# A change to a kernel

A Trainium2 kernel in raw Bass. Each change is traced through the code before it is run; then its result is given, and at the end why.

## The inputs

From the reference program:

~~~python
kernel_name = 'mk_decoder_postln_d2_seqx_r4_792e1f'
~~~

The reference program's inputs, by name, type and shape:

~~~text
x: float32 [8, 256, 256]
ctx_768: float32 [8, 256, 192]
L0_attn_W_qkv: float32 [256, 768]
L0_attn_b_qkv: float32 [768]
L0_attn_W_vconv: float32 [256, 3]
L0_xattn_Wv: float32 [128, 256]
L0_xattn_bv: float32 [128]
L0_xattn_Wt: float32 [128, 192]
L0_xattn_bt: float32 [128]
L0_ffn_w1_w: float32 [1024, 256]
L0_ffn_w1_s: float32 [1024]
L0_ffn_w2_w: float32 [1024, 256]
L0_ffn_w2_s: float32 [1024]
L0_ffn_h1_w: float32 [1024, 1024]
L0_ffn_h1_s: float32 [1024]
L0_ffn_h2_w: float32 [1024, 1024]
L0_ffn_h2_s: float32 [1024]
L0_ffn_w3_w: float32 [256, 1024]
L0_ffn_w3_s: float32 [256]
L1_attn_Wqkv: float32 [768, 256]
L1_attn_bqkv: float32 [768]
L1_attn_Wout: float32 [256, 256]
L1_attn_bout: float32 [256]
L1_attn_proj: float32 [16, 16, 64]
L1_xattn_Wq: float32 [256, 256]
L1_xattn_bq: float32 [256]
L1_xattn_Wk: float32 [192, 256]
L1_xattn_bk: float32 [256]
L1_xattn_Wv: float32 [192, 256]
L1_xattn_bv: float32 [256]
L1_xattn_Wo: float32 [256, 256]
L1_xattn_bo: float32 [256]
L1_ffn_gate_w: float32 [256, 8]
L1_ffn_w1: float32 [8, 256, 1024]
L1_ffn_b1: float32 [8, 1024]
L1_ffn_w2: float32 [8, 1024, 256]
L1_ffn_b2: float32 [8, 256]
~~~

## The kernel

This version passes the check below. Parts that the changes do not touch are left out, as marked.

~~~python
from contextlib import ExitStack
import numpy as np
import concourse.bass as bass
from concourse import mybir
F32 = mybir.dt.float32
F32R = mybir.dt.float32r
U32 = mybir.dt.uint32
ALU = mybir.AluOpType
ACT = mybir.ActivationFunctionType
AX = mybir.AxisListType
P = 128
B, S, D = 8, 256, 256
DC = 192
TT = S // P
NT = B * TT
KC = D // P
CK = DC // 2
HID = 1024
FC = HID // P
NH, DH, M = 16, 16, 64
NE = 8
SB = 512
# ... lines 23 to 28 left out
VW = 34
VH = 3
NVT = -(-NH // VH)
CW = 1024
TOPK = 2
BT = 256
XPB = B * S // BT
NBK = (TOPK * B * S - NE) // BT + NE
NONE = 1 << 20
class Engine:
    def __init__(self, sem):
        self.sem, self.count, self.queue = sem, 0, []
    def do(self, instruction, after=(), signal=None):
        if signal is None:
            self.count += 1
            signal = (self.sem, 1, self.count)
        self.queue.append((list(after), instruction, signal))
        return (signal[0], signal[2])
    def quiet(self, instruction, after=()):
        self.queue.append((list(after), instruction, None))
    def last(self):
        return (self.sem, self.count)
    def play(self, eng):
        seen = {}
        for after, instruction, signal in self.queue:
            for sem, value in after:
                if value > seen.get(id(sem), 0):
                    eng.wait_ge(sem, value)
# ... lines 57 to 60 left out
class Turns:
    def __init__(self, buffers, after=()):
        self.free = [(b, list(after)) for b in buffers]
    def take(self):
        return self.free.pop(0)
    def give(self, buffer, readers):
        self.free.append((buffer, list(readers)))
def build(nc, a, out):
# ... lines 69 to 72 left out
    with ctx:
        def sem(name):
            return ctx.enter_context(nc.semaphore(name))
        def sb(name, shape, dt=F32, scope=ctx, side="left"):
            return scope.enter_context(nc.sbuf_tensor(name, shape, dt, side=side))
# ... lines 78 to 80 left out
        banks = Turns([ctx.enter_context(nc.psum_tensor(f"bank{i}", [P, 512], F32)) for i in range(8)])
        loads = {}
        def load(name, dst, src, after=()):
            if name not in loads:
                loads[name] = [sem(f"l_{name}"), 0]
            loads[name][1] += 16
# ... lines 87 to 104 stand in the diff
                n = src.shape[0]
                fn = lambda e, dst=dst, src=src, n=n: e.transpose(dst, src, ident[0:n, 0:n])
                if i < len(parts) - 1:
                    pe.quiet(fn, after if i == 0 else ())
                else:
                    tok = pe.do(fn, after if i == 0 else ())
            return tok
        def act_do(o, i, func, after=(), **kw):
            return act.do(lambda e: e.activation(o, i, func, **kw), after)
        def tt(eng, o, x, y, op, after=()):
            return eng.do(lambda e: e.tensor_tensor(o, x, y, op), after)
        def ts(eng, o, x, s1, s2, op0, op1=None, after=()):
            if op1 is None:
                return eng.do(lambda e: e.tensor_scalar(o, x, s1, s2, op0), after)
            return eng.do(lambda e: e.tensor_scalar(o, x, s1, s2, op0, op1), after)
        def stt(o, x, s, y, op0, op1, after=(), **kw):
            return dve.do(lambda e: e.scalar_tensor_tensor(out=o, in0=x, scalar=s, in1=y, op0=op0, op1=op1, **kw),
                          after)
        def copy(eng, o, i, after=()):
            return eng.do(lambda e: e.tensor_copy(o, i), after)
        def f(ap):
            return ap.bitcast(F32)
# ... lines 127 to 140 left out
        def split_pool(hi, lo, x, after):
            t_hi = ts(pool, hi, x, 1.0, 0.0, ALU.mult, ALU.add, after=after)
            t_lo = tt(pool, lo, x, f(hi), ALU.subtract, [t_hi])
            return [t_hi, t_lo]
        def fence():
            return [x.last() for x in (pe, act, dve, pool)]
        x_tok = sb("x_tok", [P, NT, D])
        ident = sb("ident", [P, P])
        ones = sb("ones", [P, P])
        ln_stats = sb("ln_stats", [P, 2, TT, 6])
        ln_mv = sb("ln_mv", [P, 2, TT, 2])
        ln_rstd = sb("ln_rstd", [P, 2, TT])
# ... lines 153 to 157 left out
        before = sb("before", [P, P])
# ... lines 159 to 168 left out
        ctx_t = Turns([[sb(f"ctx_{n}{i}", [CK, 2, S], F32R, mid) for n in ("hi", "lo")] for i in range(2)])
        x_rows = nc.dram_tensor("x_rows", (B * S, D), F32, kind="Internal").ap()
        y_rows = nc.dram_tensor("y_rows", (TOPK * B * S, D), F32, kind="Internal").ap()
# ... lines 172 to 179 left out
            return buf[:, c, b * S:(b + 1) * S]
        def xt_tile(b, t):
            c0 = b * S + t * P
            return [(xt_hi[:, c, c0:c0 + P], xt_lo[:, c, c0:c0 + P]) for c in range(KC)]
# ... lines 184 to 205 stand in the diff
            t_tr = transposes(bank, [(bank[:, c * S + t * P:c * S + (t + 1) * P],
                                      x_tok[:, b * TT + t, c * P:(c + 1) * P])
                                     for c in range(KC) for t in range(TT)], [t_x, t_const, *free])
            hi = xt_hi[:, :, b * S:(b + 1) * S]
            lo = xt_lo[:, :, b * S:(b + 1) * S]
            done = split_bank(hi, lo, bank[:, :].rearrange("p (c t) -> p c t", c=KC), [t_tr, *xt_readers])
# ... lines 212 to 214 left out
        def weights(split, hi, lo, source, after=()):
# ... lines 216 to 223 left out
        def at(round_, gen):
            plan.append((round_, len(plan), gen))
# ... lines 226 to 237 left out
        wqkv = [sb(f"wqkv_{n}", [P, KC, 3 * D], F32R, early) for n in ("hi", "lo")]
# ... lines 239 to 261 left out
        qa = [[sb(f"qa_{n}{i}", [P, KC, S], F32R, early) for n in ("hi", "lo")] for i in range(2)]
        ka = [[sb(f"ka_{n}{i}", [P, KC, S], F32R, early) for n in ("hi", "lo")] for i in range(2)]
# ... lines 264 to 267 left out
        ctok_t = Turns([[sb(f"ctok_{n}{i}", [P, TT, D], F32R, early) for n in ("hi", "lo")] for i in range(2)])
        sm_t = Turns([sb(f"scoreA{i}", [P, 3 * P], F32, early) for i in range(2)])
        pa_t = Turns([sb(f"probA{i}", [P, 3 * P], F32, early) for i in range(2)])
        pta_t = Turns([[sb(f"probTA_{n}{i}", [P, 3 * P], F32R, early) for n in ("hi", "lo")] for i in range(2)])
# ... lines 272 to 381 left out
        wv_b = [sb(f"bwv_{n}", [P, KC, P], F32R, early) for n in ("hi", "lo")]
        wt_b = [sb(f"bwt_{n}", [CK, 2, P], F32R, early) for n in ("hi", "lo")]
# ... lines 384 to 400 left out
        vt_t = Turns([[sb(f"vt_{n}{i}", [P, 2, S], F32R, early) for n in ("hi", "lo")] for i in range(4)])
# ... lines 402 to 479 left out
        wraw_t = Turns([(i, sb(f"wraw{i}", [P, CW], F32, late, "right")) for i in range(3)], t_early)
        wpiece_t = Turns([[sb(f"wpiece_{n}{i}", [P, CW], F32R, late, "right") for n in ("hi", "lo")] for i in range(3)], t_early)
        hid = [[sb(f"hid{i}_{n}", [P, FC, SB], F32R, late, "right") for n in ("hi", "lo")] for i in range(2)]
        hf_t = Turns([sb(f"hf{i}", [P, SB], F32, late, "right") for i in range(2)], t_early)
        sg_t = Turns([sb(f"sg{i}", [P, SB], F32, late, "right") for i in range(2)], t_early)
# ... lines 485 to 495 left out
        def ffn():
# ... lines 497 to 504 left out
            for s in range(NSB):
# ... lines 506 to 568 left out
                for bi, b in enumerate(seqs):
# ... lines 570 to 582 left out
                    for t in range(TT):
                        t_y = tt(dve, r[:, t, :], bank[:, t * D:(t + 1) * D], s3b[:, :], ALU.mult,
                                 [t_mm, *t_scl, *r_free])
                    banks.give(bank, [t_y])
                    t_r = tt(dve, r[:, :, :], r[:, :, :], x_tok[:, b * TT:(b + 1) * TT, :], ALU.add,
                             [t_y, *x_ready[b]])
                    yield from layernorm(b, r, [t_r], [t_mm])
                for (wh, wl), _ in halves:
                    wpiece_t.give((wh, wl), [t_mm])
                hid_readers[0] = [t_mm]
        at(0, ffn())
        run()
        late.close()
# ... lines 596 to 627 stand in the diff
            for i, bank in enumerate(accs):
                t_e = act_do(acc_sb[:, 2 * i:2 * i + 2, :], bank[:, :].rearrange("p (j s) -> p j s", j=2),
                             ACT.Identity, [t_acc, *s_free])
                banks.give(bank, [t_e])
                toks.append(t_e)
# ... lines 633 to 663 stand in the diff
                                     for c in range(KC) for t in range(TT)], [t_ct, *free])
            ctok2_t.give(ctok, [t_tr])
            (ch, cl), ct_free = cT_t.take()
            t_cs = split_bank(ch[:, :, :], cl[:, :, :], bank[:, :].rearrange("p (c s) -> p c s", c=KC),
                              [t_tr, *ct_free])
# ... lines 669 to 671 left out
            for t in range(TT):
                t_y = product(bank[:, t * D:(t + 1) * D],
# ... lines 674 to 689 left out
        sbd = lambda name, shape, dt=F32: sb(name, shape, dt, dpart, "right")
# ... lines 691 to 707 left out
        state_d = {}
        def prelude_d(b):
            ((qh, ql), (kh, kl)), qk_free = qk_t.take()
            need = [*xt_ready[b], *t_dw, *t_db]
            toks = []
            for which, (hi, lo) in enumerate(((qh, ql), (kh, kl))):
                bank, free = banks.take()
                for c in range(KC):
                    col = (which * KC + c) * P
                    t_mm = product(bank[:, c * S:(c + 1) * S],
                                   [((dw[0][:, k, col:col + P], dw[1][:, k, col:col + P]),
                                     (xt(xt_hi, b, k), xt(xt_lo, b, k))) for k in range(KC)], [*need, *free])
                reads = split_biased([(hi[:, c, :], lo[:, c, :], bank[:, c * S:(c + 1) * S],
                                       dbias[:, which * KC + c:which * KC + c + 1]) for c in range(KC)],
# ... lines 722 to 728 stand in the diff
                               [(sh, (dw[0][:, k, 2 * D:3 * D], dw[1][:, k, 2 * D:3 * D]))
                                for k, sh in enumerate(xt_tile(b, t))], free)
            vf, vf_free = vf_t.take()
            for t in range(TT):
                t_vf = tt(dve, vf[:, t, :], bank[:, t * D:(t + 1) * D], dbv[:, :], ALU.add, [t_mm, *vf_free, *t_late])
            banks.give(bank, [t_vf])
            xb, xb_free = xb_t.take()
# ... lines 736 to 750 stand in the diff
            pair_bufs, f_free = feat_t.take()
            feat_hi, feat_lo = pair_bufs
            (qfh, kfh), (qfl, kfl) = ((x[:, 0, :], x[:, 1, :]) for x in pair_bufs)
            bank, free = banks.take()
            for w, (hi, lo) in enumerate((st["q"], st["k"])):
                t_f = product(bank[:, w * S:(w + 1) * S],
                              [((proj[0][:, j, :], proj[1][:, j, :]), (hi[:, c, :], lo[:, c, :]))],
                              [*st["qk_ready"], *t_dp, *free])
# ... lines 759 to 761 left out
            t_hi = act_do(feat_hi[:, :, :], both, ACT.Relu, [t_f, *f_free])
# ... lines 763 to 782 left out
            for g, ((ah, al), awm, t_h) in enumerate(aws):
                t_l = tt(dve, al[:, :], awm[:, :], f(ah[:, :]), ALU.subtract, [t_h])
                awm_t.give(awm, [t_h, t_l])
                aws[g] = ((ah, al), [t_h, t_l])
            yield
            if j == 0:
                st["accs"] = [banks.take() for _ in range(3)]
            for g in range(2):
                h = 2 * j + g
                (ah, al), ready = aws[g]
# ... lines 793 to 800 stand in the diff
            first_of_tile = h % VH == 0
            last_of_tile = h % VH == VH - 1 or h == NH - 1
            terms = [(t, w, cols) for t, hi, lo, cols in parts for w in (lo, hi)]
# ... lines 804 to 827 stand in the diff
        epart = ExitStack()
        sbe = lambda name, shape, dt=F32: sb(name, shape, dt, epart, "right")
        NS4 = 4
# ... lines 831 to 851 left out
        scale_e = float(DH) ** -0.5
        state_e = {}
        def prelude_e(b):
# ... lines 855 to 859 left out
            for half in range(2):
# ... lines 861 to 868 left out
                for j in range(2):
                    n = 2 * half + j
                    t_m = act_do(qm[:, j, :], bank[:, j * S:(j + 1) * S], ACT.Identity, [t_mm, *t_eb, *m_free],
                                 scale=low_rows[:, 0:1], bias=ebias[:, 2 * NS4 + n:2 * NS4 + n + 1])
                for j in range(2):
                    n = 2 * half + j
                    t_q = stt(qs[:, n, :], bank[:, j * S:(j + 1) * S], ebias[:, n:n + 1], f(qm[:, j, :]),
                              ALU.add, ALU.subtract, [t_m, *q_free])
                toks = [t_m, t_q]
# ... lines 878 to 885 stand in the diff
                    n = 2 * half + j
                    t_mm = product(bank[:, j * S:(j + 1) * S],
                                   [((ek[0][:, k, n * P:(n + 1) * P], ek[1][:, k, n * P:(n + 1) * P]),
                                     (cxh[:, k, :], cxl[:, k, :])) for k in range(2)], [*t_cx, *free])
                toks = split_biased([(kh[:, n, :], kl[:, n, :], bank[:, (n % 2) * S:(n % 2 + 1) * S],
                                      ebias[:, NS4 + n:NS4 + n + 1]) for n in (2 * half, 2 * half + 1)],
# ... lines 892 to 898 stand in the diff
                               [((cxh[:, k, t * P:(t + 1) * P], cxl[:, k, t * P:(t + 1) * P]),
                                 (ev[0][:, k, :], ev[1][:, k, :])) for k in range(2)], free)
            ctx_t.give((cxh, cxl), [t_mm])
            vf, vf_free = vf_t.take()
            for t in range(TT):
                t_vf = tt(dve, vf[:, t, :], bank[:, t * D:(t + 1) * D], ebv[:, :], ALU.add, [t_mm, *t_eb, *vf_free])
            banks.give(bank, [t_vf])
            xb, xb_free = xb_t.take()
# ... lines 907 to 913 stand in the diff
            qs, (kh, kl) = st["q"], st["k"]
            bank, free = banks.take()
            for t in range(TT):
                o = bank[:, t * S:(t + 1) * S]
                q = qs[rows, n, t * P:(t + 1) * P]
                t_s = matmuls([(o, q, kl[rows, n, :]), (o, q, kh[rows, n, :])], [*st["qk_ready"], *free])
            if h == NH - 1:
                qs_t.give(qs, [t_s])
                ks_t.give((kh, kl), [t_s])
            sc, sc_free = se_t.take()
            small, sm_free = sme_t.take()
# ... lines 925 to 939 stand in the diff
            bank, free = banks.take()
            t_t = transposes(bank, [(bank[:, kt * S + t * P:kt * S + (t + 1) * P], pr[:, t, kt * P:(kt + 1) * P])
                                    for kt in range(TT) for t in range(TT)], [t_p, *free])
            pe_t.give(pr, [t_t])
            (ph, pl), pt_free = pte_t.take()
            both = bank[:, :].rearrange("p (k s) -> p k s", k=TT)
            t_hi = act_do(ph[:, :, :], both, ACT.Identity, [t_t, *pt_free])
            yield
            ready = [t_hi, tt(dve, pl[:, :, :], both, f(ph[:, :, :]), ALU.subtract, [t_hi])]
            banks.give(bank, ready)
            yield
            if h == 0:
# ... lines 952 to 959 stand in the diff
        ridx_t = Turns([(sbe(f"ridx{i}", [P, TT, NE], U32), sbe(f"slot{i}", [P, TT, TOPK], U32)) for i in range(2)],
                       t_d)
        t_seen = [t_rt[-1]]
        t_codes, t_rows = [], []
        def route(b):
            t_store = sp.do(lambda e: e.dma_start(
                x_rows[b * S:(b + 1) * S, :].rearrange("(t p) d -> p t d", p=P), x_tok[:, b * TT:(b + 1) * TT, :]),
# ... lines 967 to 969 left out
            t_x = tt(pool, xtf[:, :, :], f(xt_hi[:, :, b * S:(b + 1) * S]), f(xt_lo[:, :, b * S:(b + 1) * S]), ALU.add,
# ... lines 971 to 1048 left out
            xs = x_tok[:, b * TT:(b + 1) * TT, :]
            t_a = tt(dve, xs, bank[:, :].rearrange("p (t d) -> p t d", t=TT), xs, ALU.add,
                     [t_b, t_store, *x_ready[b], *xt_ready[b]])
            banks.give(bank, [t_a])
            x_ready[b] = [t_a]
        def finish_e(b):
# ... lines 1055 to 1066 stand in the diff
        mid.close()
        t_e = fence()
        fpart = ExitStack()
# ... lines 1070 to 1084 stand in the diff
        past = sbf("past", [P, NE])
        expert_of = sbf("expert_of", [P, NBK])
        row_stats = sbf("row_stats", [P, 4])
        row_i = sbf("row_i", [P, 1], U32)
        wrow_i = sbf("wrow_i", [P, NBK], U32)
        block_codes = sbf("block_codes", [NBK, BT], U32)
        block_codes_f = sbf("block_codes_f", [NBK, BT])
# ... lines 1092 to 1101 left out
        bank, free = banks.take()
# ... lines 1103 to 1110 left out
        t_p = ts(dve, past[:, :], ends[:, :], row_no[:, 0:1], None, ALU.is_le, after=[t_n])
        t_p = dve.do(lambda e: e.tensor_reduce(row_stats[:, 0:1], past[:, :], AX.X, ALU.add), [t_p])
        t_p = tt(dve, past[:, :], past[:, :], ends[:, :], ALU.mult, [t_p])
        t_p = dve.do(lambda e: e.tensor_reduce(row_stats[:, 1:2], past[:, :], AX.X, ALU.max), [t_p])
        t_p = stt(row_stats[:, 2:3], row_stats[:, 0:1], float(XPB), row_no[:, :], ALU.mult, ALU.add, [t_p])
        t_p = tt(dve, row_stats[:, 2:3], row_stats[:, 2:3], row_stats[:, 1:2], ALU.subtract, [t_p])
        t_p = ts(dve, row_i[:, :], row_stats[:, 2:3], float(NE * XPB), None, ALU.min, after=[t_p])
# ... lines 1118 to 1120 left out
        for i in range(1, NE - 1):
            t_w = stt(expert_of[:, :], block_no[:, :], ends[:, i:i + 1], expert_of[:, :], ALU.is_ge, ALU.add, [t_w])
        t_w = ts(dve, wrow_i[:, :], expert_of[:, :], float(P), row_no[:, 0:1], ALU.mult, ALU.add, after=[t_w])
        raws = {}
        def gather_weights(j):
            (i, raw1), free1 = w1r_t.take()
            (i2, raw2), free2 = w2r_t.take()
            t_1 = gather(f"w1raw{i}", raw1[:, :], a["F_w1"], wrow_i[:, j:j + 1], [t_w, *free1])
# ... lines 1129 to 1135 stand in the diff
                                for t in range(BR)], [t_c, *free])
        t_c = copy(dve, code_f[:, :], bank[:, 0:BR * NBK], [t_t])
        banks.give(bank, [t_c])
        t_slot = copy(dve, slot_i[:, :], code_f[:, :], [t_c])
        t_f = ts(dve, token_f[:, :], code_f[:, :], float(B * S), float(-B * S), ALU.is_ge, ALU.mult, after=[t_c])
        t_f = tt(dve, token_f[:, :], token_f[:, :], code_f[:, :], ALU.add, [t_f])
        t_tok = ts(dve, token_i[:, :], token_f[:, :], float(B * S - 1), None, ALU.min, after=[t_f])
        xgs, xgTs, split_ws, ybanks = {}, {}, {}, {}
        t_y_rows = []
        def gather_x(j):
            (i, xg), free = xg_t.take()
            for t in range(BR):
                t_g = gather(f"xg{i}", xg[:, t, :], x_rows, token_i[:, t * NBK + j:t * NBK + j + 1],
                             [t_tok, *t_rows, *free])
            xgs[j] = (i, xg, t_g)
        def block_x(j):
            i, xg, t_g = xgs.pop(j)
            bank, free = banks.take()
            t_tr = transposes(bank, [(bank[:, c * BT + t * P:c * BT + (t + 1) * P], xg[:, t, c * P:(c + 1) * P])
                                     for c in range(KC) for t in range(BR)], [t_g, *free])
            xg_t.give((i, xg), [t_tr])
            (xh, xl), x_free = xg_split_t.take()
            toks = split_bank(xh[:, :, :], xl[:, :, :], bank[:, :].rearrange("p (c t) -> p c t", c=KC),
                              [t_tr, *x_free])
            banks.give(bank, toks)
# ... lines 1161 to 1196 stand in the diff
                t_g = act_do(gf[:, u * BT:(u + 1) * BT], bank[:, u * BT:(u + 1) * BT], ACT.Gelu, [t_mm, *gf_free],
                             bias=bias)
            banks.give(bank, [t_g])
# ... lines 1200 to 1211 stand in the diff
            ybank, free = ybanks[j]
            for u in range(PAIR):
                fc = q * PAIR + u
                for t in range(BR):
                    o = ybank[:, t * D:(t + 1) * D]
# ... lines 1217 to 1236 stand in the diff
                    ysb[:, t, :], None, bounds_check=TOPK * B * S - 1, oob_is_err=False),
                    [t_s, t_slot], signal_for(f"y_rows{n}"))
# ... lines 1239 to 1265 stand in the diff
                                        x_tok[:, b * TT:(b + 1) * TT, :]), x_ready[b], (out_sem, 16, stored[0]))
        stored = [0]
        for b in range(B):
            at(b, combine(b))
# ... lines 1270 to 1272 left out
        def _(e):
            pe.play(e)
        @block.scalar
        def _(e):
            act.play(e)
        @block.vector
        def _(e):
            dve.play(e)
        @block.gpsimd
        def _(e):
            pool.play(e)
        @block.sync
        def _(e):
            sp.play(e)
# ... lines 1287 to 1293 stand in the diff
    g = {k: np.asarray(v) for k, v in inputs.items()}
    def rows(w, n=P):
        return w.reshape(w.shape[0] // n, n, *w.shape[1:]).swapaxes(0, 1)
    def cols(v):
        return v.reshape(-1, P).T
    def wide(v):
        return np.broadcast_to(v, (P, v.shape[0]))
# ... lines 1301 to 1303 left out
    tri = np.tril(np.ones((P, P), np.float32))
    L0, L1 = "L0_", "L1_"
    w12 = np.stack([g[L0 + "ffn_w1_w"].T.reshape(KC, P, 4, 2, P), g[L0 + "ffn_w2_w"].T.reshape(KC, P, 4, 2, P)])
    w12 = w12.transpose(3, 2, 0, 4, 1, 5).reshape(4, P, CW)
    square = [g[L0 + f"ffn_{n}_w"].T.reshape(FC, P, FC, P).transpose(2, 1, 0, 3).reshape(FC, P, CW) for n in ("h1", "h2")]
    w3 = g[L0 + "ffn_w3_w"].T.reshape(2, 4, P, D).transpose(0, 2, 1, 3).reshape(2, P, CW)
    proj = np.zeros((P, NH // 2, 2, M), np.float32)
# ... lines 1311 to 1316 stand in the diff
        .astype(np.float32),
        "mask_d": np.concatenate([tri.T, np.ones((P, P), np.float32), tri.T], 1),
        "low_rows": (np.arange(P) % 32 >= 16).astype(np.float32)[:, None],
        "iota8": np.broadcast_to(np.arange(NE, dtype=np.float32), (P, NE)),
        "x": rows(g["x"].reshape(B * S, D)),
        "xT": rows(g["x"].reshape(B * S, D).T),
        "ctxT": rows(g["ctx_768"].reshape(B * S, DC).T, CK),
# ... lines 1324 to 1339 left out
        "E_wk": rows(slots(g[L1 + "xattn_Wk"]), CK),
        "E_b": np.concatenate([cols(slots(g[L1 + "xattn_bq"])), cols(slots(g[L1 + "xattn_bk"]))], 1),
        "E_wv": rows(g[L1 + "xattn_Wv"], CK),
        "E_bv": wide(g[L1 + "xattn_bv"]),
        "E_wo": rows(g[L1 + "xattn_Wo"]),
        "E_bo": wide(g[L1 + "xattn_bo"]),
        "gate_w": rows(g[L1 + "ffn_gate_w"]),
# ... lines 1347 to 1352 stand in the diff
        "row_no": np.arange(P, dtype=np.float32)[:, None],
        "F_b2": g[L1 + "ffn_b2"],
    }
    nc = _bacc.Bacc("TRN2", target_bir_lowering=False, num_devices=1)
    arrays = {f"in_{k}": np.ascontiguousarray(v) for k, v in laid.items()}
# ... lines 1358 to 1363 left out
~~~

## The check

Each version is built for the chip and then run in the instruction-level simulator with its race detector on. The run must end, and the outputs must be finite and agree with the reference within bounds. A version can fail by a data race, a semaphore race, a deadlock, NaN or inf, wrong values, a read of memory that it has not written, or a refusal by the build. The simulator fills memory that was never written with NaN and refuses most reads of bytes that still belong to an earlier tile.

## Change 1, to the kernel above

~~~diff
--- before.py
+++ after.py
@@ -87,18 +87,19 @@
             return sp.do(lambda e: e.dma_start(dst, src), after, (loads[name][0], 16, loads[name][1]))
         def matmuls(terms, after=()):
             n = len(terms)
-            for i, (o, st, mv) in enumerate(terms):
+            for i, (o, st, mv, *own) in enumerate(terms):
                 def mm(e, o=o, st=st, mv=mv, i=i):
                     return e.matmul(o, st, mv, start=(i == 0), stop=(i == n - 1))
+                need = [*(after if i == 0 else ()), *(own[0] if own else ())]
                 if i < n - 1:
-                    pe.quiet(mm, after if i == 0 else ())
+                    pe.quiet(mm, need)
                 else:
-                    tok = pe.do(mm, after if i == 0 else ())
+                    tok = pe.do(mm, need)
             return tok
         def product(o, pairs, after=()):
             terms = []
-            for (sh, sl), (mh, ml) in pairs:
-                terms += [(o, sl, mh), (o, sh, ml), (o, sh, mh)]
+            for (sh, sl), (mh, ml), *own in pairs:
+                terms += [(o, sl, mh, *own), (o, sh, ml), (o, sh, mh)]
             return matmuls(terms, after)
         def transposes(bank, parts, after=()):
             for i, (dst, src) in enumerate(parts):
@@ -184,22 +185,29 @@
         x_ready = [None] * B
         xt_ready = [None] * B
         ln_turn = [0]
+        ln_readers = [[], []]
         def layernorm(b, r, r_ready, xt_readers, last=False):
             i = ln_turn[0] % 2
             ln_turn[0] += 1
             for t in range(TT):
                 t_st = dve.do(lambda e, t=t: e.bn_stats(ln_stats[:, i, t, :], r[:, t, :]), r_ready if t == 0 else ())
             for t in range(TT):
-                t_mv = dve.do(lambda e, t=t: e.bn_aggr(ln_mv[:, i, t, :], ln_stats[:, i, t, :]), [t_st])
+                t_mv = dve.do(lambda e, t=t: e.bn_aggr(ln_mv[:, i, t, :], ln_stats[:, i, t, :]),
+                              [t_st, *ln_readers[i]])
             t_ve = ts(dve, ln_rstd[:, i, :], ln_mv[:, i, :, 1], EPS_LN, None, ALU.add, after=[t_mv])
             t_rs = tt(pool, ln_rstd[:, i, :], ln_rstd[:, i, :], minus_half[:, 0:TT], ALU.pow, [t_ve, t_const])
             yield
+            if last:
+                t_s = stt(ln_mv[:, i, :, 0], ln_mv[:, i, :, 0], -1.0, ln_rstd[:, i, :], ALU.mult, ALU.mult, [t_rs])
+                for t in range(TT):
+                    t_x = act_do(x_tok[:, b * TT + t, :], r[:, t, :], ACT.Identity, [t_s],
+                                 scale=ln_rstd[:, i, t:t + 1], bias=ln_mv[:, i, t, 0:1])
+                x_ready[b] = ln_readers[i] = [t_x]
+                return
             for t in range(TT):
                 t_x = ts(dve, x_tok[:, b * TT + t, :], r[:, t, :], ln_mv[:, i, t, 0:1], ln_rstd[:, i, t:t + 1],
                          ALU.subtract, ALU.mult, after=[t_rs])
             x_ready[b] = [t_x]
-            if last:
-                return
             r_bufs.give(r, [t_x])
             yield
             bank, free = banks.take()
@@ -596,32 +604,33 @@
         t_late = fence()
         part = ExitStack()
         sbp = lambda name, shape, dt=F32, scope=part, side="left": sb(name, shape, dt, scope, side)
-        vpad2_t = Turns([sbp(f"vheads{i}", [P, TT, NH, P], F32R) for i in range(1)])
+        v_heads = sbp("v_heads", [P, TT, NH, P], F32R)
         acc_sb_t = Turns([sbp(f"accT{i}", [P, NVT, S]) for i in range(1)])
         ctok2_t = Turns([sbp(f"ctxtok{i}", [P, TT, D]) for i in range(2)])
-        sum_t = Turns([sbp(f"csum{i}", [P, NH, DH]) for i in range(2)])
         rin_t = Turns([sbp(f"crin{i}", [P, NH]) for i in range(2)])
         cT_t = Turns([[sbp(f"ctxT_{n}{i}", [P, KC, S], F32R) for n in ("hi", "lo")] for i in range(1)])
-        vf_t = Turns([sbp(f"vf{i}", [P, TT, D]) for i in range(1)])
+        join = sbp("join", [P, VH * (DH + 1)])
+        t_join = load("join", join[:, :], a["join"], t_late)
+        vf_t = Turns([sbp(f"vf{i}", [P, TT, D]) for i in range(2)])
         xb_t = Turns([sbp(f"xb{i}", [P, TT, D]) for i in range(2)])
-        t_vheads = []
-        for v, _ in vpad2_t.free:
-            t_z = pool.do(lambda e, v=v: e.memset(f(v[:, :, :, :]), 0.0), t_late)
-            for g in range(VH):
-                heads = v[:, :, g::VH, g * VW + 2 * DH:g * VW + 2 * DH + 1]
-                t_z = pool.do(lambda e, heads=heads: e.memset(f(heads), 1.0), [t_z])
-            t_vheads.append(t_z)
-        def place_values(v, vf, after):
-            toks = []
-            for g in range(VH):
-                nh = len(range(g, NH, VH))
-                for t in range(TT):
-                    src = vf[:, t, :].rearrange("p (h d) -> p h d", h=NH)[:, g::VH, :]
-                    hi = v[:, t, g::VH, g * VW:g * VW + DH]
-                    lo = v[:, t, g::VH, g * VW + DH:g * VW + 2 * DH]
-                    t_hi = copy(dve, hi, src, after)
-                    toks.append(tt(dve, lo, src, f(hi), ALU.subtract, [t_hi]))
-            return toks
+        t_z = pool.do(lambda e: e.memset(f(v_heads[:, :, :, :]), 0.0), t_late)
+        for g in range(VH):
+            heads = v_heads[:, :, g::VH, g * VW + 2 * DH:g * VW + 2 * DH + 1]
+            t_z = pool.do(lambda e, heads=heads: e.memset(f(heads), 1.0), [t_z])
+        v_readers = [[t_z] for _ in range(NVT)]
+        def place(state, b, i):
+            st = state[b]
+            n = min(VH, NH - i * VH)
+            step = P + VW if n > 1 else P
+            cols = v_heads[:, :, :, :].rearrange("p t h c -> p t (h c)")[:, :, i * VH * P:i * VH * P + n * step]
+            cols = cols.rearrange("p t (h c) -> p t h c", h=n)
+            hi, lo = cols[:, :, :, 0:DH], cols[:, :, :, DH:2 * DH]
+            src = st["vf"][:, :, i * VH * DH:(i * VH + n) * DH].rearrange("p t (h d) -> p t h d", h=n)
+            st["v_ready"][i] = split_pool(hi, lo, src, [st["t_vf"], *v_readers[i]])
+            if i == NVT - 1:
+                vf_t.give(st["vf"], [pool.last()])
+            return
+            yield
         def finish_heads(b, accs, t_acc, delta, wo, t_wo, xb, t_xb, xt_readers, then=None):
             acc_sb, s_free = acc_sb_t.take()
             toks = []
@@ -633,31 +642,21 @@
             yield
             ctok, c_free = ctok2_t.take()
             for t in range(TT):
-                csum, cs_free = sum_t.take()
                 rin, ri_free = rin_t.take()
-                h0 = 0
-                for tiles in ((0, 1, 2), (3, 4, 5)):
-                    nh = min(NH, (tiles[-1] + 1) * VH) - tiles[0] * VH
-                    bank, free = banks.take()
-                    parts = []
-                    for j, tile in enumerate(tiles):
-                        rows = VW * min(VH, NH - tile * VH)
-                        parts.append((bank[:, j * VH * VW:j * VH * VW + rows], acc_sb[0:rows, tile, t * P:(t + 1) * P]))
-                    t_tr = transposes(bank, parts, [*toks, *free])
-                    view = bank[:, 0:nh * VW].rearrange("p (h w) -> p h w", w=VW)
-                    hi_lo = view[:, :, 0:2 * DH].rearrange("p h (two d) -> p h d two", two=2)
-                    t_sum = dve.do(lambda e, csum=csum, h0=h0, nh=nh, hi_lo=hi_lo: e.tensor_reduce(
-                        csum[:, h0:h0 + nh, :], hi_lo, AX.X, ALU.add), [t_tr, *cs_free])
-                    t_den = ts(dve, rin[:, h0:h0 + nh], view[:, :, 2 * DH], delta, None, ALU.add,
-                               after=[t_tr, *ri_free])
-                    banks.give(bank, [t_sum, t_den])
-                    h0 += nh
+                bank, free = banks.take()
+                for i in range(NVT):
+                    n = min(VH, NH - i * VH)
+                    c0 = i * VH * (DH + 1)
+                    t_g = matmuls([(bank[:, c0:c0 + n * (DH + 1)], acc_sb[0:n * VW, i, t * P:(t + 1) * P],
+                                    join[0:n * VW, 0:n * (DH + 1)])], [*toks, t_join, *free])
+                view = bank[:, 0:NH * (DH + 1)].rearrange("p (h w) -> p h w", h=NH)
+                t_den = ts(dve, rin[:, :], view[:, :, DH], delta, None, ALU.add, after=[t_g, *ri_free])
                 t_ri = dve.do(lambda e, rin=rin: e.reciprocal(rin[:, :], rin[:, :]), [t_den])
-                t_ct = tt(dve, ctok[:, t, :].rearrange("p (h d) -> p h d", h=NH), csum[:, :, :],
-                          rin[:, :, None].to_broadcast([P, NH, DH]), ALU.mult, [t_ri, t_sum, *c_free])
-                sum_t.give(csum, [t_ct])
+                t_ct = tt(dve, ctok[:, t, :].rearrange("p (h d) -> p h d", h=NH), view[:, :, 0:DH],
+                          rin[:, :, None].to_broadcast([P, NH, DH]), ALU.mult, [t_ri, *c_free])
+                banks.give(bank, [t_ct])
                 rin_t.give(rin, [t_ct])
-            acc_sb_t.give(acc_sb, [t_tr])
+            acc_sb_t.give(acc_sb, [t_g])
             yield
             bank, free = banks.take()
             t_tr = transposes(bank, [(bank[:, c * S + t * P:c * S + (t + 1) * P], ctok[:, t, c * P:(c + 1) * P])
@@ -722,7 +721,7 @@
                                      [t_mm, *t_db, *qk_free])
                 banks.give(bank, reads)
                 toks += reads
-            yield
+                yield
             bank, free = banks.take()
             for t in range(TT):
                 t_mm = product(bank[:, t * D:(t + 1) * D],
@@ -736,15 +735,8 @@
             for t in range(TT):
                 t_xb = tt(pool, xb[:, t, :], x_tok[:, b * TT + t, :], dbo[:, :], ALU.add,
                           [*x_ready[b], *t_db, *xb_free, *t_late])
-            state_d[b] = dict(q=(qh, ql), k=(kh, kl), qk_ready=toks, vf=vf, t_vf=t_vf, xb=xb, t_xb=t_xb, xt_last=t_mm)
-        def place(state, b, zeroed):
-            st = state[b]
-            v, v_free = vpad2_t.take()
-            st["v"] = v
-            st["v_ready"] = place_values(v, st["vf"], [st["t_vf"], *v_free, *zeroed])
-            vf_t.give(st["vf"], st["v_ready"])
-            return
-            yield
+            state_d[b] = dict(q=(qh, ql), k=(kh, kl), qk_ready=toks, vf=vf, t_vf=t_vf, xb=xb, t_xb=t_xb, xt_last=t_mm,
+                           v_ready=[None] * NVT)
         def pair_d(b, j):
             st = state_d[b]
             c = 2 * j // (NH // KC)
@@ -793,8 +785,6 @@
                 weighted_values(st, h, [(0, ah[:, 0:S], al[:, 0:S], slice(0, S)),
                                         (1, ah[:, S:S + P], al[:, S:S + P], slice(P, S))], ready)
                 aw_t.give((ah, al), [pe.last()])
-            if j == NH // 2 - 1:
-                vpad2_t.give(st["v"], [pe.last()])
         def weighted_values(st, h, parts, ready):
             bank, bank_free = st["accs"][h // VH // 2]
             base = (h // VH % 2) * S
@@ -804,24 +794,29 @@
             for i, (t, w, cols) in enumerate(terms):
                 o = bank[:, base + cols.start:base + cols.stop]
                 mm = lambda e, o=o, t=t, w=w, i=i: e.matmul(
-                    o, st["v"][:, t, h, :], w, start=(first_of_tile and i == 0),
+                    o, v_heads[:, t, h, :], w, start=(first_of_tile and i == 0),
                     stop=(last_of_tile and i == len(terms) - 1), skip_group_check=True)
-                after = [*ready, *st["v_ready"], *bank_free] if i == 0 else ()
+                after = [*ready, *st["v_ready"][h // VH], *bank_free] if i == 0 else ()
                 if i == len(terms) - 1:
                     pe.do(mm, after)
                 else:
                     pe.quiet(mm, after)
+            if last_of_tile:
+                v_readers[h // VH] = [pe.last()]
         def finish_d(b):
             st = state_d[b]
             yield from finish_heads(b, [x for x, _ in st["accs"]], pe.last(), DELTA, dwo, t_dwo,
                                     st["xb"], st["t_xb"], [st["xt_last"]])
         per_b = NH // 2
+        first_d = 3
         for b in range(B):
-            at(max(0, 2 + per_b * b - 3), prelude_d(b))
+            base = first_d + per_b * b
+            at(base - 3, prelude_d(b))
             for j in range(per_b):
-                at(2 + per_b * b + j, pair_d(b, j))
-            at(2 + per_b * b + 3, place(state_d, b, t_vheads))
-            at(2 + per_b * b + per_b + 3, finish_d(b))
+                at(base + j, pair_d(b, j))
+            for i in range(NVT):
+                at(base + min(VH * i + 2, NH - 1) // 2 - 1 if b else base - 1 + i // 3, place(state_d, b, i))
+            at(base + per_b + 3, finish_d(b))
         run()
         dpart.close()
         t_d = fence()
@@ -878,8 +873,8 @@
                 banks.give(bank, toks)
                 qm_t.give(qm, toks)
                 ready += toks
+                yield
             t_xt = t_mm
-            yield
             for half in range(2):
                 bank, free = banks.take()
                 for j in range(2):
@@ -892,7 +887,7 @@
                                     [t_mm, *t_eb, *k_free])
                 banks.give(bank, toks)
                 ready += toks
-            yield
+                yield
             bank, free = banks.take()
             for t in range(TT):
                 t_mm = product(bank[:, t * D:(t + 1) * D],
@@ -907,7 +902,8 @@
             for t in range(TT):
                 t_xb = tt(pool, xb[:, t, :], x_tok[:, b * TT + t, :], ebo[:, :], ALU.add,
                           [*x_ready[b], *t_eb, *xb_free])
-            state_e[b] = dict(q=qs, k=(kh, kl), qk_ready=ready, vf=vf, t_vf=t_vf, xb=xb, t_xb=t_xb, xt_last=t_xt)
+            state_e[b] = dict(q=qs, k=(kh, kl), qk_ready=ready, vf=vf, t_vf=t_vf, xb=xb, t_xb=t_xb, xt_last=t_xt,
+                           v_ready=[None] * NVT)
         def head_e(b, h):
             st = state_e[b]
             rows, n = slice(32 * (h % 4), 32 * (h % 4) + 32), h // 4
@@ -925,15 +921,17 @@
             mx, nmx = small[:, 0:TT], small[:, TT:2 * TT]
             lim = CLAMP / scale_e
             yield
-            t_c = ts(dve, sc[:, :, :], bank[:, :].rearrange("p (t s) -> p t s", t=TT), lim, -lim, ALU.min, ALU.max,
-                     after=[t_s, *sc_free])
+            for t in range(TT):
+                t_c = dve.do(lambda e, t=t, bank=bank: e.tensor_scalar(
+                    sc[:, t, :], bank[:, t * S:(t + 1) * S], lim, None, ALU.min, ALU.max, accum_out=mx[:, t:t + 1]),
+                             [t_s, *sc_free, *sm_free])
             banks.give(bank, [t_c])
-            t_mx = dve.do(lambda e: e.tensor_reduce(mx, sc[:, :, :], AX.X, ALU.max), [t_c, *sm_free])
-            t_nm = ts(dve, nmx, mx, -scale_e, None, ALU.mult, after=[t_mx])
+            t_nm = ts(dve, nmx, mx, -lim, -scale_e, ALU.max, ALU.mult, after=[t_c])
+            t_cl = ts(pool, sc[:, :, :], sc[:, :, :], lim, -lim, ALU.min, ALU.max, after=[t_c])
             yield
             pr, p_free = pe_t.take()
             for t in range(TT):
-                t_p = act_do(pr[:, t, :], sc[:, t, :], ACT.Exp, [t_nm, *p_free], scale=scale_e, bias=nmx[:, t:t + 1])
+                t_p = act_do(pr[:, t, :], sc[:, t, :], ACT.Exp, [t_nm, t_cl, *p_free], scale=scale_e, bias=nmx[:, t:t + 1])
             se_t.give(sc, [t_p])
             sme_t.give(small, [t_p])
             yield
@@ -952,8 +950,6 @@
                 st["accs"] = [banks.take() for _ in range(3)]
             weighted_values(st, h, [(kt, ph[:, kt, :], pl[:, kt, :], slice(0, S)) for kt in range(TT)], ready)
             pte_t.give((ph, pl), [pe.last()])
-            if h == NH - 1:
-                vpad2_t.give(st["v"], [pe.last()])
         xtf_t = Turns([sbe(f"xtf{i}", [P, KC, S]) for i in range(1)], t_d)
         rt_t = Turns([sbe(f"route{i}", [P, TT, 13, NE]) for i in range(2)], t_d)
         gT_t = Turns([sbe("gatesT", [NE, S])], t_d)
@@ -1055,12 +1051,15 @@
             st = state_e[b]
             yield from finish_heads(b, [x for x, _ in st["accs"]], pe.last(), 0.0, eo, t_eo,
                                     st["xb"], st["t_xb"], [st["xt_last"]], route)
+        first_e = 10
         for b in range(B):
-            at(max(0, 4 + NH * b - 5), prelude_e(b))
+            base = first_e + NH * b
+            at(base - 10, prelude_e(b))
             for h in range(NH):
-                at(4 + NH * b + h, head_e(b, h))
-            at(4 + NH * b + 4, place(state_e, b, []))
-            at(4 + NH * b + NH + 4, finish_e(b))
+                at(base + h, head_e(b, h))
+            for i in range(NVT):
+                at(base + min(VH * i + 2, NH - 1) - 6, place(state_e, b, i))
+            at(base + NH + 4, finish_e(b))
         run()
         epart.close()
         part.close()
@@ -1070,15 +1069,17 @@
         sbf = lambda name, shape, dt=F32: sb(name, shape, dt, fpart, "right")
         BR = BT // P
         PAIR = 2
+        NQ = FC // PAIR
+        AHEAD = 2
         W1C = KC * HID + FC
-        w1r_t = Turns([(i, sbf(f"w1raw{i}", [P, W1C])) for i in range(3)], t_e)
-        w2r_t = Turns([(i, sbf(f"w2raw{i}", [P, FC * D])) for i in range(3)], t_e)
-        w1_t = Turns([[sbf(f"w1_{n}{i}", [P, KC, HID], F32R) for n in ("hi", "lo")] for i in range(2)], t_e)
-        w2_t = Turns([[sbf(f"w2_{n}{i}", [P, FC, D], F32R) for n in ("hi", "lo")] for i in range(2)], t_e)
-        xg_t = Turns([(i, sbf(f"xg{i}", [P, BR, D])) for i in range(3)], t_e)
+        w1r_t = Turns([(i, sbf(f"w1raw{i}", [P, W1C])) for i in range(4)], t_e)
+        w2r_t = Turns([(i, sbf(f"w2raw{i}", [P, FC * D])) for i in range(4)], t_e)
+        w1_t = Turns([[sbf(f"w1_{n}{i}", [P, KC, PAIR * P], F32R) for n in ("hi", "lo")] for i in range(4)], t_e)
+        w2_t = Turns([[sbf(f"w2_{n}{i}", [P, PAIR, D], F32R) for n in ("hi", "lo")] for i in range(6)], t_e)
+        xg_t = Turns([(i, sbf(f"xg{i}", [P, BR, D])) for i in range(4)], t_e)
         xg_split_t = Turns([[sbf(f"xgT_{n}{i}", [P, KC, BT], F32R) for n in ("hi", "lo")] for i in range(2)], t_e)
         gf_t = Turns([sbf(f"gf{i}", [P, PAIR * BT]) for i in range(2)], t_e)
-        gh_t = Turns([[sbf(f"gh_{n}{i}", [P, PAIR, BT], F32R) for n in ("hi", "lo")] for i in range(3)], t_e)
+        gh_t = Turns([[sbf(f"gh_{n}{i}", [P, PAIR, BT], F32R) for n in ("hi", "lo")] for i in range(4)], t_e)
         ysb_t = Turns([(i, sbf(f"yblock{i}", [P, BR, D])) for i in range(3)], t_e)
         counts = sbf("counts", [P, NE])
         ends = sbf("ends", [P, NE])
@@ -1129,7 +1130,6 @@
             t_2 = gather(f"w2raw{i2}", raw2[:, :], a["F_w2"], wrow_i[:, j:j + 1], [t_w, *free2])
             raws[j] = (i, raw1, t_1, i2, raw2, t_2)
         gather_weights(0)
-        gather_weights(1)
         t_c = copy(dve, block_codes_f[:, :], block_codes[:, :], [t_bc])
         bank, free = banks.take()
         t_t = transposes(bank, [(bank[:, t * NBK:(t + 1) * NBK], block_codes_f[:, t * P:(t + 1) * P])
@@ -1161,36 +1161,35 @@
             xgTs[j] = ((xh, xl), toks)
         def split_w(j, q):
             i, raw1, t_1, i2, raw2, t_2 = raws[j]
-            if q == 0:
-                split_ws[j] = (w1_t.take(), w2_t.take(), [])
-            ((h1, l1), free1), ((h2, l2), free2), toks = split_ws[j]
-            cols = slice(q * PAIR * P, (q + 1) * PAIR * P)
-            w1 = raw1[:, 0:KC * HID].rearrange("p (k n) -> p k n", k=KC)[:, :, cols]
-            fcs = slice(q * PAIR, (q + 1) * PAIR)
-            w2 = raw2[:, :].rearrange("p (k n) -> p k n", k=FC)[:, fcs, :]
-            t_h1 = act_do(h1[:, :, cols], w1, ACT.Identity, [t_1, *free1])
-            t_h2 = act_do(h2[:, fcs, :], w2, ACT.Identity, [t_2, *free2])
-            t_l1 = tt(dve, l1[:, :, cols], w1, f(h1[:, :, cols]), ALU.subtract, [t_h1, t_1])
-            t_l2 = tt(pool, l2[:, fcs, :], w2, f(h2[:, fcs, :]), ALU.subtract, [t_h2, t_2])
-            toks.append(([t_h1, t_l1], [t_h2, t_l2]))
+            (h1, l1), free1 = w1_t.take()
+            (h2, l2), free2 = w2_t.take()
+            w1 = raw1[:, 0:KC * HID].rearrange("p (k n) -> p k n", k=KC)[:, :, q * PAIR * P:(q + 1) * PAIR * P]
+            w2 = raw2[:, q * PAIR * D:(q + 1) * PAIR * D].rearrange("p (k n) -> p k n", k=PAIR)
+            t_h1 = act_do(h1[:, :, :], w1, ACT.Identity, [t_1, *free1])
+            t_h2 = act_do(h2[:, :, :], w2, ACT.Identity, [t_2, *free2])
+            t_l1 = tt(dve, l1[:, :, :], w1, f(h1[:, :, :]), ALU.subtract, [t_h1, t_1])
+            t_l2 = [tt(eng, l2[:, u, :], w2[:, u, :], f(h2[:, u, :]), ALU.subtract, [t_h2, t_2])
+                    for u, eng in enumerate((dve, pool))]
+            split_ws[(j, q)] = ((h1, l1), [t_h1, t_l1], (h2, l2), [t_h2, *t_l2])
         def block_pair(j, q):
             if q == 0:
-                if j + 2 < NBK:
-                    gather_weights(j + 2)
-                    gather_x(j + 2)
-            if j + 1 < NBK:
-                split_w(j + 1, q)
-                if q == PAIR:
-                    block_x(j + 1)
-            ((h1, l1), _), ((h2, l2), _), w_ready = split_ws[j]
+                if j + 3 < NBK:
+                    gather_weights(j + 3)
+                    gather_x(j + 3)
+            ahead = (j * NQ + q + AHEAD) // NQ, (q + AHEAD) % NQ
+            if ahead[0] < NBK:
+                split_w(*ahead)
+            if q == NQ - 2 and j + 1 < NBK:
+                block_x(j + 1)
+            (h1, l1), w1_ready, (h2, l2), w2_ready = split_ws.pop((j, q))
             (xh, xl), x_ready_j = xgTs[j]
             i, raw1, _, i2, raw2, _ = raws[j]
             bank, free = banks.take()
             for u in range(PAIR):
-                fcols = slice((q * PAIR + u) * P, (q * PAIR + u + 1) * P)
+                fcols = slice(u * P, (u + 1) * P)
                 t_mm = product(bank[:, u * BT:(u + 1) * BT],
                                [((h1[:, k, fcols], l1[:, k, fcols]), (xh[:, k, :], xl[:, k, :])) for k in range(KC)],
-                               [*x_ready_j, *w_ready[q][0], *free])
+                               [*x_ready_j, *w1_ready, *free])
             gf, gf_free = gf_t.take()
             for u in range(PAIR):
                 bias = raw1[:, KC * HID + q * PAIR + u:KC * HID + q * PAIR + u + 1]
@@ -1200,12 +1199,13 @@
             (gh, gl), g_free = gh_t.take()
             ready = split_dve(gh[:, :, :], gl[:, :, :], gf[:, :].rearrange("p (u s) -> p u s", u=PAIR), [t_g, *g_free])
             gf_t.give(gf, ready)
-            last = q == FC // PAIR - 1
+            w1_t.give((h1, l1), [t_mm])
+            last = q == NQ - 1
             if last:
-                w1_t.give((h1, l1), [t_mm])
                 xg_split_t.give((xh, xl), [t_mm])
                 w1r_t.give((i, raw1), [t_g])
-                w2r_t.give((i2, raw2), w_ready[q][1])
+                w2r_t.give((i2, raw2), w2_ready)
+            yield
             yield
             if q == 0:
                 ybanks[j] = banks.take()
@@ -1217,20 +1217,21 @@
                     st = slice(t * P, (t + 1) * P)
                     for n, (hh, ww) in enumerate(((gl, h2), (gh, l2), (gh, h2))):
                         mm = lambda e, o=o, st=st, hh=hh, ww=ww, n=n, t=t, u=u, fc=fc: e.matmul(
-                            o, hh[:, u, st], ww[:, fc, :], start=(fc == 0 and n == 0 and t == 0),
+                            o, hh[:, u, st], ww[:, u, :], start=(fc == 0 and n == 0 and t == 0),
                             stop=(fc == FC - 1 and n == 2), skip_group_check=True)
-                        after = [*ready, *w_ready[q][1], *free] if n == 0 else ()
+                        after = [*ready, *w2_ready, *free] if n == 0 else ()
                         if n == 2 and t == BR - 1 and u == PAIR - 1:
                             t_y = pe.do(mm, after)
                         else:
                             pe.quiet(mm, after)
             gh_t.give((gh, gl), [t_y])
+            w2_t.give((h2, l2), [t_y])
             if not last:
                 return
-            w2_t.give((h2, l2), [t_y])
             (n, ysb), y_free = ysb_t.take()
             t_s = act_do(ysb[:, :, :], ybank[:, :].rearrange("p (t d) -> p t d", t=BR), ACT.Identity, [t_y, *y_free])
             banks.give(ybank, [t_s])
+            yield
             for t in range(BR):
                 t_o = pool.do(lambda e, t=t: e.indirect_dma_start(
                     y_rows, bass.IndirectOffsetOnAxis(ap=slot_i[:, t * NBK + j:t * NBK + j + 1], axis=0),
@@ -1239,27 +1240,34 @@
             ysb_t.give((n, ysb), [t_o])
             t_y_rows[:] = [*t_y_rows[-2:], t_o]
         gather_x(0)
-        gather_x(1)
-        for q in range(FC // PAIR):
+        for j in (1, 2):
+            gather_weights(j)
+            gather_x(j)
+        for q in range(AHEAD):
             split_w(0, q)
         block_x(0)
         for j in range(NBK):
-            for q in range(FC // PAIR):
-                at((FC // PAIR) * j + q, block_pair(j, q))
+            for q in range(NQ):
+                at(NQ * j + q, block_pair(j, q))
         run()
-        yc_t = Turns([(i, sbf(f"yc{i}", [P, TOPK, TT, D])) for i in range(2)], t_e)
+        fpart.close()
+        t_f = fence()
+        cpart = ExitStack()
+        ycs = [sb(f"yc{b}", [P, TOPK, TT, D], F32, cpart, "right") for b in range(B)]
+        yc_ready = []
+        for b in range(B):
+            for k in range(TOPK):
+                t_l = load(f"yc{b}", ycs[b][:, k, :, :],
+                           y_rows.rearrange("(k b t p) d -> k b p t d", k=TOPK, b=B, t=TT)[k, b], [*t_y_rows, *t_f])
+            yc_ready.append(t_l)
         def combine(b):
-            (i, yc), free = yc_t.take()
-            for k in range(TOPK):
-                t_l = load(f"yc{i}", yc[:, k, :, :],
-                           y_rows.rearrange("(k b t p) d -> k b p t d", k=TOPK, b=B, t=TT)[k, b], [*t_y_rows, *free])
+            yc, t_l = ycs[b], yc_ready[b]
             for t in range(TT):
                 for k in range(TOPK):
                     n = b * TT + t
                     t_a = stt(x_tok[:, n, :], yc[:, k, t, :], shares[:, n, k:k + 1], x_tok[:, n, :], ALU.mult, ALU.add,
                               [t_l, *x_ready[b]])
                     x_ready[b] = [t_a]
-            yc_t.give((i, yc), [t_a])
             yield from layernorm(b, x_tok[:, b * TT:(b + 1) * TT, :], [t_a], [], last=True)
             stored[0] += 16
             sp.do(lambda e: e.dma_start(out[b * TT:(b + 1) * TT].rearrange("t p d -> p t d"),
@@ -1287,7 +1295,7 @@
             e.wait_ge(out_sem, stored[0])
             for s, value in dram_sems.values():
                 e.wait_ge(s, value)
-        fpart.close()
+        cpart.close()
 def kernel(**inputs):
     import concourse.bacc as _bacc
     from concourse.bass_utils import run_bass_kernel_spmd as _run
@@ -1311,6 +1319,12 @@
     for h in range(NH):
         r = h % (P // DH) * DH
         proj[r:r + DH, h // 2, h % 2, :] = g[L1 + "attn_proj"][h]
+    join = np.zeros((P, VH, DH + 1), np.float32)
+    for n in range(VH):
+        for d in range(DH):
+            join[n * VW + d, n, d] = join[n * VW + DH + d, n, d] = 1
+        join[n * VW + 2 * DH, n, DH] = 1
+    join = join.reshape(P, VH * (DH + 1))
     laid = {
         "ident": np.eye(P, dtype=np.float32),
         "mask_a": np.concatenate([np.where(tri > 0, 0, MASKED), np.zeros((P, P)), np.where(tri > 0, 0, MASKED)], 1)
@@ -1347,6 +1361,7 @@
         "F_w1": np.concatenate([g[L1 + "ffn_w1"].reshape(NE, KC, P, HID).transpose(0, 2, 1, 3).reshape(NE * P, KC * HID),
                                 g[L1 + "ffn_b1"].reshape(NE, FC, P).transpose(0, 2, 1).reshape(NE * P, FC)], 1),
         "F_w2": g[L1 + "ffn_w2"].reshape(NE, FC, P, D).transpose(0, 2, 1, 3).reshape(NE * P, FC * D),
+        "join": join,
         "before": np.triu(np.ones((P, P), np.float32), 1),
         "codes": np.arange(TOPK * B * S, dtype=np.uint32).reshape(TOPK, NT, P).transpose(2, 1, 0),
         "block_no": np.broadcast_to(np.arange(NBK, dtype=np.float32), (P, NBK)),
~~~

### Trace

1. Hunks in order.
- `matmuls`/`product` accept an optional extra wait list per term.
- `layernorm` gains `ln_readers` and an ACT ending for `last`.
- One `v_heads` buffer replaces `vpad2_t`, with `v_readers` per tile; a `join` load; `vf_t` has 2 buffers; `sum_t` goes.
- `finish_heads` uses six matmuls against `join` in one bank in place of transposes and reduces.
- The preludes yield more often; `place` runs per tile on pool; rounds move to `first_d`, `first_e`.
- `head_e` uses `accum_out`; the clamp from below moves to pool.
- The expert part has smaller weight pieces, `AHEAD = 2`, gathers three blocks ahead, two extra yields.
- `combine` gets eight `yc` buffers in `cpart`; `join` is added to the inputs.

2. `matmuls`: with no own list, `need` equals the old `after` at i=0 and is empty later. The printed calls pass two-element pairs, so nothing changes.

3. `layernorm`, last. The chain is bn_stats after `t_a`, bn_aggr after `[t_st, *ln_readers[i]]`, `t_ve`, pool `t_rs`, `t_s`, ACT. Does ACT overwrite `x_tok` before bn_stats has read it? `t_mv` waits on the second bn_stats, so no. Slot i returns two calls later: combine(0) sets `ln_readers[0]` in round 1 and combine(2) reads it in round 2. bn_aggr therefore waits for the ACT readers of `ln_mv` and `ln_rstd`. Algebra: bias = -mean·rstd, scale = rstd; correct. The output DMA waits on `t_x`, whose counter value implies both ACT writes.

4. Column view in `place`. For n=3 the step is 128+34=162, so heads sit at 0, 162, 324 within the tile, that is head·128 plus g·34, as before. For i=4 the slice ends at 1536+486=2022, under 2048; for i=5, n=1, 1920+128=2048. Columns 32 of each head's piece keep the ones, and the rest keep the zeros. The pool operands have three free dims (t, h, d) and lie in SBUF. The Trainium skill gives tensor_tensor three 3-D patterns and takes partitions apart from the element steps, so this fits.

5. Run order: the body of `run` is left out, but the old program constrains it. `head_e` prints five yields before `weighted_values`, so old head 15 gave `vpad2_t` at its base+20, the round in which the next `place` took the only buffer. Older generators must go first within a round. The same argument for the old D schedule puts the weighted step four rounds after the pair starts.

6. D rounds. The prelude's printed steps are at base-3, -2, -1; state exists at base-1. For b=0, `place` runs at base-1 (i 0..2), after the older prelude, and at base (i 3..5). For b=1, i=0..5 run at base+0, 1, 3, 4, 6, 6. Tile i's last head of the previous sequence, pair m=(3i+2)//2, is weighted at base+m-4; `place` runs at base+m-1, so `v_readers[i]` is current. Its first reader runs at base+3i//2+4, later than `place` throughout. No `None` is unpacked. `vf` is given at base+6 and taken next at base+7, with two buffers.

7. E rounds: with the yield that stands in the left-out lines before them, the printed prelude steps run base-9 to base-5. `place` runs at base-4 up to base+9 (i=5). The previous last reader of tile i is at base+m-11, `place` at base+m-6, and the first new reader at base+3i+5. `vf` goes back at base+9 and is wanted at base+11. `qs` is held from base-10 to base+15; the next take is base+6 and the one after base+22, so two buffers suffice. The old take at base+11 already needed two. The depth is in left-out lines, as are any yields at 855 to 868.

8. `v_heads` order: pool waits on `[st["t_vf"], *v_readers[i]]`, at first `t_z`, after all memsets. PE waits on both split tokens for every head. `vf` is freed by `pool.last()`, a cumulative count.

9. `finish_heads`: matmul i uses `acc_sb[0:102]` and `join[0:102, 0:51]`, the last 34 rows and 17 columns. Columns total 272, within one 512-column bank. Could a later start flag damage an earlier group? The Trainium skill's PSUM page says that the flag clears bits, not data, and each group here is a single matmul, so earlier sums stand. Join rows 34n+d and 34n+16+d feed column 17n+d; row 34n+32 feeds 17n+16. The pad row is zero. `t_ct` has one PSUM input and `t_den` precedes it, so giving the bank on `t_ct` is enough. `join` is loaded after `t_late` and waited for as `t_join`.

10. `head_e`: `sc` becomes min(x, lim) with a row maximum in `mx`; `nmx` clamps that at -lim, equal to the old maximum after clamping. Even a seed of 0 would leave a legal softmax shift. Pool rewrites `sc` after `t_c`; ACT waits on `t_nm` and `t_cl`. `mx` waits on `sm_free`. Does the builder accept `None` for the second scalar beside `ALU.max`? Nothing printed settles this; it stays a residual doubt.

11. Expert part. Unit r takes w1 and w2 at round r-2. w1 is given at r: three held of four. w2 is given at r+2, before unit r+2 takes: four of six. `gh` needs three of four. Raw weights j, j+1, j+2, j+3 fill four slots, with j-1 given one round earlier. Releasing raw1 on `t_g` covers the DVE readers, since `t_g` follows `t_mm`, which follows `t_l1` of the last piece. raw2's release lists ACT, DVE and pool tokens, all cumulative. `ybank` lives from 4j+2 to 4j+5; the next is taken at 4j+6. `split_w(1,0)` at round 2 finds `raws[1]`. The space of these pools falls: +8224+8192-16384-8192+2048+4096 = -2016 bytes.

12. `part` grows: +2048 for vf, -2048 for csum, +204 for `join`. The total cannot be formed.

13. `cpart` reuses fpart's bytes. The loads wait on `t_f` and three `t_y_rows`, one per `y_rows{n}` semaphore at its final value, so every scatter has read its `ysb` and landed. Gathers were all consumed by fenced engines. Each `yc` semaphore is waited for at 32, its full count.

14. Every wait names an instruction emitted earlier, so no cycle forms. No fault is found. The riskiest new access is pool rewriting a tile of `v_heads` while PE may still read it; `v_readers[h // VH] = [pe.last()]` closes it. Remaining risk is the form of `accum_out`, hidden pool depths and 204 bytes of space. The forecast is a pass.

Verdict before the run: it passes the check (chance of passing: 82 in 100).

### Result

The version passed the check.

## Why change 1 passed

A near version failed with a data race:

~~~text
PsumBankConflict: PSUM bank conflict (core 0): PE WRITE(bank4) and the earlier DVE READ(bank4) both use PSUM bank 4, partitions 0-31, and nothing orders them: the earlier instruction is DVE instruction #1229 and engine PE is only synchronized with DVE instructions through #1223.
[cut]
~~~

From that version to this one:

~~~diff
--- before.py
+++ after.py
@@ -923,6 +923,6 @@
             yield
             for t in range(TT):
-                t_c = dve.do(lambda e, t=t: e.tensor_scalar(sc[:, t, :], bank[:, t * S:(t + 1) * S], lim, None, ALU.min,
-                                                            ALU.max, accum_out=mx[:, t:t + 1]),
+                t_c = dve.do(lambda e, t=t, bank=bank: e.tensor_scalar(
+                    sc[:, t, :], bank[:, t * S:(t + 1) * S], lim, None, ALU.min, ALU.max, accum_out=mx[:, t:t + 1]),
                              [t_s, *sc_free, *sm_free])
             banks.give(bank, [t_c])
~~~

The easiest place to break is `head_e`. Its new `tensor_scalar` is queued by a raw `dve.do(lambda ...)`, and `Engine` stores the instruction in `queue`; the lambda is called only when `play` runs, after every generator has finished. Between queueing and playing, the same generator rebinds `bank` at the second `bank, free = banks.take()`, for the transposes. A Python closure reads a name when called, so the lambda must freeze it: `lambda e, t=t, bank=bank:` does, while `sc` and `mx` are bound once per head. The other helpers (`ts`, `tt`, `act_do`) take access patterns as arguments and so freeze them.

The near version has only `t=t`. Its instruction therefore reads the bank taken later, while its wait `t_s` and `banks.give(bank, [t_c])` still concern the score bank. Neither orders that read against whichever generator holds the other bank at that moment. The message fits: a DVE read of bank 4, and a PE write there synchronized with DVE only through #1223, not #1229. The message does not name the line, but the two versions differ only in the bank that this `tensor_scalar` reads, so #1229 is one of these instructions. The rule is in the code and Python's closure semantics; the bank-conflict rule is in the message and the PSUM page.

On a chip. No chip run of this version is shown, and a pass in the simulator leaves that open.

The trace in hindsight. The forecast was right, but no step decided the closest risk: step 10 checked `sc`, `mx` and the waits of the new lambda, never which `bank` it reads when played.

Step 6 has a false formula: "m=(3i+2)//2" gives 8 at i=5; the code's `min(VH * i + 2, NH - 1) // 2` gives 7. The rounds listed there (6 for i=5) are right, and the margins hold. Step 11's "`gh` needs three of four" is also off: `gh` is taken in round r and given back in round r+2, before unit r+2 takes its own (the order the step itself uses for w2), so two are held; the error is on the safe side.

The result settles step 10's doubt about `None` beside `ALU.max` and step 12's 204 bytes. Steps 5 to 7 lean on the left-out `run` and pool depths; step 3's "combine(0) sets ln_readers[0]" assumes an even count of earlier layernorm calls, which left-out lines decide. Step 14's riskiest access, the rewrite of `v_heads`, is indeed closed by `v_readers`.

To carry over. When a change replaces a helper call with a raw lambda queued for later, list each name the lambda reads and check whether the enclosing generator rebinds it before the queue is played; a rebound PSUM bank must be frozen, as a default argument or by a helper that takes the access pattern as an argument, or the waits guard a different bank.
